# A change to a kernel

A Trainium2 kernel in raw Bass. Each change is traced through the code before it is run; then its result is given, and at the end why.

## The inputs

From the reference program:

~~~python
kernel_name = 'mk_xattn_ffn_d2_seqx_r8_82fae3'
~~~

The reference program's inputs, by name, type and shape:

~~~text
x: float32 [64, 128, 128]
ctx_1024: float32 [64, 120, 128]
L0_xattn_W: float32 [128, 128]
L0_xattn_b: float32 [128]
L0_ffn_gate_w: float32 [128, 8]
L0_ffn_sh_gate: float32 [128, 256]
L0_ffn_sh_up: float32 [128, 256]
L0_ffn_sh_down: float32 [256, 128]
L0_ffn_rt_gate: float32 [8, 128, 256]
L0_ffn_rt_up: float32 [8, 128, 256]
L0_ffn_rt_down: float32 [8, 256, 128]
L1_xattn_Wq: float32 [128, 128]
L1_xattn_bq: float32 [128]
L1_xattn_Wk: float32 [128, 128]
L1_xattn_bk: float32 [128]
L1_xattn_Wv: float32 [128, 128]
L1_xattn_bv: float32 [128]
L1_ffn_W_in: float32 [2040, 128]
L1_ffn_b_in: float32 [2040]
L1_ffn_W_out: float32 [128, 2040]
~~~

## The kernel

This version passes the check below. Parts that the changes do not touch are left out, as marked.

~~~python
from contextlib import ExitStack
import numpy as np
import concourse.bass as bass
from concourse import mybir
F32 = mybir.dt.float32
F32R = mybir.dt.float32r
BF16 = mybir.dt.bfloat16
I32 = mybir.dt.int32
ALU = mybir.AluOpType
ACT = mybir.ActivationFunctionType
AX = mybir.AxisListType
P = 128
B = 64
KEYS = 120
G = 4
NG = B // G
W = G * P
KW = G * KEYS
XB = 4
E = 8
# ... lines 21 to 23 left out
HGS = (8, 8)
G0 = (0, 8)
HG = HGS[0]
# ... lines 27 to 32 left out
HR = HRS[0]
MB, MT = HBS[0], HTILES[0]
QUADS = ((0, 4), (4, 4), (8, 4), (12, 4))
# ... lines 36 to 40 left out
def constants():
# ... lines 42 to 55 left out
    before = np.triu(np.ones((P, P), np.float32), 1) - 1.0
    rank = np.broadcast_to(np.arange(E, 0, -1, dtype=np.float32), (P, E))
    tile = np.broadcast_to(np.arange(MT, dtype=np.float32), (P, MT))
    pack = np.broadcast_to(float(E) ** (np.arange(MT, dtype=np.float32) % G), (P, MT))
# ... lines 60 to 62 left out
    return np.ascontiguousarray(np.concatenate([ident, inner, leaves, before, rank, tile, pack,
                                                *(k.reshape(P, -1) for k in keep)], 1).astype(np.float32))
C_ID, C_IN, C_LV, C_BEF = 0, P, 2 * P, 3 * P
C_RANK = 4 * P
C_TILE = C_RANK + E
C_PACK = C_TILE + MT
C_KEEP = C_PACK + MT
C_END = C_KEEP + E * B
def program(nc, x, ctx_kv, ctx_t, w0, b0, gate, sh_gate, sh_up, sh_down, rt_gate, rt_up, rt_down,
# ... lines 72 to 75 left out
    with ExitStack() as ctx:
# ... lines 77 to 89 left out
        before = sb("before", [P, P], BF16)
# ... lines 91 to 113 left out
        SCORE = sb("SCORE", [P, B])
# ... lines 115 to 131 left out
        class Cut:
            def __init__(self, start, end):
                self.at, self.end = start, end
            def take(self, name, n, parts=P, dt=F32):
                size = n if dt != BF16 else n // 2
                t = nc.alloc_sbuf_tensor_at(name, [parts, n], dt, offset=arena_base + 4 * self.at)
                self.at += -(-size // 8) * 8
                assert self.at <= self.end, name
# ... lines 140 to 142 left out
        def bank(i, n=512, parts=P):
            return PS[0:parts, 512 * i:512 * i + n]
# ... lines 145 to 156 left out
        xn2T_h, xn2T_l = (cut.take(n, W, dt=F32R) for n in ("xn2T_h", "xn2T_l"))
        GATE_hl = cut.take("GATE_hl", P, dt=F32R)
        xs = cut.two("xsa", W)
        cut = Cut(TREE_W // 2, TREE_W)
        late_rows = [cut.take(f"late_rows{i}", W) for i in range(XB)]
# ... lines 162 to 166 left out
        scatter_end = cut.at
# ... lines 168 to 175 left out
        LGT = cut.take("LGT", W)
# ... lines 177 to 222 left out
        w0_step, gate_step, gate_done = sem("w0_step"), sem("gate_step"), sem("gate_done")
# ... lines 224 to 226 left out
        (a_k0_ps, a_k0, a_k1_ps, a_k1, a_v_ps, a_v, a_st1, a_mv1, a_ve1, a_rs1, a_xn, a_xnT_ps, a_xnT,
         a_s_ps, a_max, a_exp, a_pT_ps, a_pT, a_pv_ps, a_rec, a_x1, a_st2, a_mv2, a_ve2, a_rs2, a_xn2, a_rows,
         a_x2T_ps, a_x2h, a_x2l, a_g_ps, a_gT, a_lgT_ps,
         a_lg) = (sem(n) for n in (
             "a_k0_ps", "a_k0", "a_k1_ps", "a_k1", "a_v_ps", "a_v", "a_st1", "a_mv1", "a_ve1", "a_rs1", "a_xn",
             "a_xnT_ps", "a_xnT", "a_s_ps", "a_max", "a_exp", "a_pT_ps", "a_pT", "a_pv_ps", "a_rec",
             "a_x1", "a_st2", "a_mv2", "a_ve2", "a_rs2", "a_xn2", "a_rows", "a_x2T_ps", "a_x2h", "a_x2l",
             "a_g_ps", "a_gT", "a_lgT_ps", "a_lg"))
        s_gu_ps, s_sil, s_act_d, s_y_ps, s_add, s_w_hi, s_w = (
            sem(n) for n in ("s_gu_ps", "s_sil", "s_act_d", "s_y_ps", "s_add", "s_w_hi", "s_w"))
        top_done, route_step, r_oh, r_cnt, r_read, scored, placed, routed, dve_passed, pool_passed = (
            sem(n) for n in ("top_done", "route_step", "r_oh", "r_cnt", "r_read", "scored", "placed", "routed",
                             "dve_passed", "pool_passed"))
        k_act, k_scaled, k_in, scattered = sem("k_act"), sem("k_scaled"), sems("k_in", XB), sems("scattered", XB)
        late_in, k_late = sems("late_in", XB), sem("k_late")
# ... lines 242 to 264 left out
        def rows_of(k):
            return late_rows[k - HG - XB] if k >= HG + XB else xs[k % XB]
        def all_scattered(eng, units):
            for v in range(XB):
                eng.wait_ge(scattered[v], 16 * G * len(range(v, units, XB)))
# ... lines 270 to 272 left out
        def first(g):
            return isinstance(g, int) and g == 0
        def below(g, n):
            return isinstance(g, int) and g < n
        def last(g, n):
            return isinstance(g, int) and g >= NG - n
# ... lines 279 to 285 left out
        ROUTES = {HG - 1: "choose0", HG: "choose0", HG + 2: "choose1", HG + 3: "count", NG + 1: "pack", NG + 2: "all"}
        SCATTER_FROM = HG + 4
        CALLS = [0, 6, 12, 18, 24, 30, 32]
        SCALED_IN = {HG + 4: (1, 2), HG + 5: (3,), HG + 6: (4, 5), HG + 7: (6,), HG + 8: (7,)}
        def phase_a(body):
            def stage(n):
                return n if 0 <= n < NG else None
            for f in range(NG + 3):
# ... lines 294 to 297 left out
        def turned_by_act(g):
            return HG + 1 <= g <= HG + 2
        def quad_of(m):
            return [q for q, (start, n) in enumerate(QUADS) if start <= m < start + n][0]
        def ends_quad(m):
            return m is not None and m + 1 in [start + n for start, n in QUADS]
        def half_of(q):
            return 0 if QUADS[q][0] < HG else 1
        V_POOL = HG + 4
        FIRST_EARLY = HR + 2
        def c_bank(h, n, b):
            return 7 if below(h, n) else b
        def phase_c(eng, body):
            body(0, 0, None)
            with eng.Fori(0, NG // 2 - 2) as i:
                body(2 * i + 1, 1, i)
                body(2 * i + 2, 0, i)
            for g in range(NG - 3, NG):
# ... lines 316 to 325 left out
        def _(sp):
            for u in range(2):
                sp.sem_inc(r_out[u], 16)
                sp.sem_inc(stored[u], 16)
            def load_group(g, u):
                sp.dma_start(by_tile(cols(X, g * W, W)),
                             x[bass.ds(g * G, G), :, :].rearrange("b s d -> s b d")).then_inc(x_in[u], 16)
                sp.dma_start(by_tile(ctxT[u], KEYS),
                             ctx_t[bass.ds(g * G, G), :, :].rearrange("b d s -> d b s")).then_inc(ct_in[u], 16)
            def load_context(g, u):
                sp.dma_start(by_tile(ctx_rows[u]),
                             ctx_kv[bass.ds(g * G, G), :, :].rearrange("b s d -> s b d")).then_inc(c_in[u], 16)
            load_group(0, 0)
            sp.wait_ge(w_att, 16 * len(ATT_W))
# ... lines 340 to 342 left out
            for dst, src in LATE_W:
                sp.dma_start(dst, src).then_inc(w_late, 16)
            sp.wait_ge(a_k1_ps, 1)
            load_group(2, 0)
            gate_up = WGU.rearrange("p (e n) -> p e n", e=E)
            def zero_slots(h, start):
                n = HTILES[h] // 2
                sp.dma_start(x_sorted[h][start * P:(start + n) * P, :].rearrange("(t p) d -> p t d", p=P),
                             zeros.unsqueeze(1).to_broadcast([P, n, P])).then_inc(zeroed, 16)
            def load_later(g):
# ... lines 353 to 358 left out
                if g == 7:
                    zero_slots(1, HTILES[1] // 2)
                if g == 8:
                    sp.dma_start(win_f, w_in).then_inc(w_tree, 16)
                if g == 9:
                    sp.dma_start(by_tile(wout_f), w_out.rearrange("(c i) h -> i c h", c=2 * TREES)).then_inc(w_tree, 16)
                if g == 10:
                    sp.dma_start(gate_up[:, :, 0:FI], rt_gate.rearrange("e h i -> h e i")).then_inc(w_exp, 16)
                if g == 11:
                    sp.dma_start(gate_up[:, :, FI:], rt_up.rearrange("e h i -> h e i")).then_inc(w_exp, 16)
                if g == 12:
                    sp.dma_start(by_tile(WD), rt_down.rearrange("e (c i) h -> i (e c) h", c=FC)).then_inc(w_exp, 16)
            def load_rows(k):
                v, i = k % XB, k // XB
                if k >= HG + XB:
                    sp.wait_ge(a_g_ps, NG)
                elif i:
                    sp.wait_ge(scattered[v], 16 * G * i)
                sp.wait_ge(a_rows, 16 * (k + 1))
                sp.dma_start(by_tile(rows_of(k)), rows2[k * G:(k + 1) * G, :, :].rearrange("b s d -> s b d")
                             ).then_inc(late_in[v] if k >= HG + XB else k_in[v], 16)
            def a_body(g):
                if g < NG - 2:
                    sp.wait_ge(a_pv_ps, g + 1)
                    load_context(g + 2, g % 2)
                if g < NG - 3:
                    sp.wait_ge(a_k1_ps, g + 2)
                    load_group(g + 3, (g + 1) % 2)
                sp.wait_ge(a_xn2, g + 1)
                sp.dma_start(rows2[g * G:(g + 1) * G, :, :].rearrange("b s d -> s b d"),
                             by_tile(xn2)).then_inc(a_rows, 16)
            sp.wait_ge(zero_done, 1)
            for g in range(NG):
                if g == HG:
                    for k in range(XB):
                        load_rows(k)
                if g == HG + 4:
                    load_rows(4)
                if g == HG + 5:
                    load_rows(5)
                    load_rows(6)
                if g == HG + 6:
                    load_rows(7)
                if g == HG + 7:
# ... lines 403 to 406 left out
            def r_load(r, u, h):
                sp.dma_start(by_tile(xs_in[u]),
                             slots(x_sorted, r, h)).then_inc(r_in[u], 16)
            def r_next(r, u, h):
                sp.wait_ge(r_xT_ps, r + 1)
                r_load(r + 2, u, h)
            all_scattered(sp, HG)
            sp.wait_ge(a_pv_ps, NG)
            r_load(0, 0, 0)
            r_load(1, 1, 0)
            for k in range(HG + 2, NG):
# ... lines 418 to 420 left out
            all_scattered(sp, NG)
            for r in range(HR - 2, NR - 2):
                r_next(r, r % 2, 1)
            with sp.Fori(0, NG // 2) as i:
                for u in range(2):
                    sp.wait_ge(t_res, 2 * i + u + 1)
                    sp.dma_start(out[bass.ds((2 * i + u) * G, G), :, :].rearrange("b s d -> s b d"),
                                 by_tile(res[u])).then_inc(stored[u], 16)
            for u in range(2):
                sp.wait_ge(stored[u], 16 * (NG // 2 + 1))
            sp.wait_ge(a_rows, 16 * NG)
            sp.wait_ge(zeroed, 16 * 4)
        @block.gpsimd
        def _(pool):
# ... lines 435 to 439 left out
            def rstd(s, g, mv_done, ve_done, rs_done):
                pool.wait_ge(mv_done, g + 1)
                pool.tensor_tensor(ve[:, s, :], mv[:, s, :, 1], eps[:, :], ALU.add).then_inc(ve_done, 1)
                pool.wait_ge(ve_done, g + 1)
                pool.tensor_tensor(rs[:, s, :], ve[:, s, :], neg_half[:, :], ALU.pow).then_inc(rs_done, 1)
            def scale(k):
                v = k % XB
                rows = by_tile(rows_of(k))
                pool.wait_ge(k_in[v], 16 * (k // XB + 1))
                pool.tensor_tensor(rows, rows,
                                   SCORE[:, k * G:(k + 1) * G].unsqueeze(2).to_broadcast([P, G, P]),
                                   ALU.mult).then_inc(k_scaled, 1)
# ... lines 452 to 463 stand in the diff
            def a_body(f, g, l, m, u, calls=(), route=None, rows=()):
                if f is not None:
                    rstd(0, f, a_mv1, a_ve1, a_rs1)
                if calls and calls[0] == 0:
                    pool.wait_ge(zeroed, 16 * 4)
                    pool.wait_ge(placed, 1)
                half = (len(calls) + 1) // 2
                for t in calls[:half]:
                    scatter(t, 0, HG)
                if g is not None and g < V_POOL:
                    pool.wait_ge(a_v, g + 1)
                    row = by_tile(cols(V, g * W, W))
                    pool.tensor_tensor(row, row, bvr[:, :].unsqueeze(1).to_broadcast([KEYS, G, P]),
                                       ALU.add).then_inc(a_vb, 1)
                if g is not None:
                    rstd(1, g, a_mv2, a_ve2, a_rs2)
                for t in calls[half:]:
                    scatter(t, 0, HG)
                if route == "count":
# ... lines 483 to 491 stand in the diff
            def gather(h, u, half):
                pool.tensor_copy(idx[:, u, :], cols(POS, h * G, G)).then_inc(c_idx, 1)
                pool.wait_ge(c_idx, h + 1)
                pool.sem_inc(pool_passed, 1)
                for j in range(G):
                    pool.indirect_dma_start(tile(ys[u], j), None, y_sorted[half],
                                            bass.IndirectOffsetOnAxis(ap=idx[:, u, j:j + 1], axis=0)
                                            ).then_inc(y_in[u], 16)
            all_scattered(pool, NG)
            for u in range(2):
                pool.wait_ge(r_out[u], 16 * (len(range(u, HR, 2)) + 1))
            gather(0, 0, 0)
# ... lines 504 to 518 left out
            with pool.Fori(0, HG // 2 - 2) as i:
                c_body(2 * i + 1, 1, 0)
                c_body(2 * i + 2, 0, 0)
            with pool.Fori(HG // 2 - 2, NG // 2 - 2) as i:
                c_body(2 * i + 1, 1, 1)
                c_body(2 * i + 2, 0, 1)
            for g in range(NG - 3, NG):
                c_body(g, g % 2, 1)
        @block.scalar
        def _(act):
            for weights, done in ((FIRST_W, w_id), (ATT_W, w_att)):
                for dst, src in weights:
                    act.dma_start(dst, src).then_inc(done, 16)
            def r_evac_x(r, u):
                act.wait_ge(r_xT_ps, r + 1)
                act.activation(xsT[u], bank(0), ACT.Copy).then_inc(r_xT, 1)
            def score(h):
                act.wait_ge(top_done, (2, 4)[h])
                act.activation(SCORE[:, B0[h]:B0[h] + HBS[h]], top[:, 0:HBS[h]], ACT.Sigmoid).then_inc(scored, 1)
            def scale(k):
                v = k % XB
                act.wait_ge(k_in[v], 16 * (k // XB + 1))
                for j in range(G):
                    i = act.activation(tile(xs[v], j), tile(xs[v], j), ACT.Identity,
                                       scale=SCORE[:, k * G + j:k * G + j + 1])
# ... lines 544 to 550 stand in the diff
                                       scale=SCORE[:, k * G + j:k * G + j + 1])
                i.then_inc(k_late, 1)
            def evac_keys(f):
                act.wait_ge(a_k1_ps, f + 1)
# ... lines 555 to 568 stand in the diff
                        act.wait_ge(a_pT_ps, g)
                        act.wait_ge(a_x1, g)
                    for j in range(G):
                        i = act.activation(tile(prob, j, KEYS), tile(bank(1, KW), j, KEYS), ACT.Exp,
                                           bias=nmax[:, j:j + 1], accum_out=ssum[:, j:j + 1])
                    i.then_inc(a_exp, 1)
                if first(g):
                    evac_keys(0)
                if l is not None:
                    act.wait_ge(a_x2T_ps, l + 1)
                    if not first(l):
                        act.wait_ge(a_g_ps, l)
                    act.activation(xn2T_h, bank(2), ACT.Copy).then_inc(a_x2h, 1)
                if f is not None:
                    act.wait_ge(a_k0_ps, f + 1)
                    act.activation(K0T, bank(0, KW), ACT.Copy).then_inc(a_k0, 1)
                    if g is not None and turned_by_act(g):
                        act.wait_ge(a_pT_ps, g + 1)
                        act.activation(probT, bank(1, W, KEYS), ACT.Copy).then_inc(a_pT, 1)
                    if route == "count":
                        act.wait_ge(r_cnt, 1)
                        act.activation(et(counts), by_tile(COUNTS_IN[0][1], E).rearrange("p t e -> p e t"), ACT.Copy)
                        act.activation(ahead, COUNTS_IN[0][0], ACT.Copy).then_inc(r_read, 1)
                        score(0)
                for k in rows:
                    scale(k)
# ... lines 595 to 600 stand in the diff
                        act.wait_ge(s_y_ps, l)
                    act.activation(s_act, PS[:, 4 * 512:6 * 512], ACT.Silu).then_inc(s_sil, 1)
                if f is not None and f < V_POOL:
                    act.wait_ge(a_v_ps, f + 1)
                    act.activation(cols(V, f * W, W), bank(3, W, KEYS), ACT.Copy).then_inc(a_v, 1)
                if f is not None and not first(f):
# ... lines 607 to 612 stand in the diff
                act.wait_ge(c_xnT_ps, h + 1)
                if not first(h):
                    act.wait_ge(c_s_ps, h)
                act.activation(xn3T, bank(c_bank(h, 2, 5)), ACT.Identity, bias=1.0).then_inc(c_xnT, 1)
            def c_softmax(h):
                act.wait_ge(c_shift, h + 1)
                act.activation(prob1, prob1, ACT.Exp, scale=SCALE).then_inc(c_exp, 1)
            def c_pT_evac(h):
                act.wait_ge(c_pT_ps, h + 1)
                if not first(h):
                    act.wait_ge(c_pv_ps, h)
                act.activation(prob1T, bank(c_bank(h, 1, 5), W, KEYS), ACT.Copy).then_inc(c_pT, 1)
            def c_x4_high(h):
                act.wait_ge(c_x4T_ps, h + 1)
                act.activation(x4T_h, bank(7), ACT.Copy).then_inc(c_x4h, 1)
            def r_silu(r, v):
                n = pair_tiles(r, v)
                act.wait_ge(r_gu_ps, 2 * r + v + 1)
                pair = by_tile(PS[:, 512 * (1 + 2 * v):512 * (1 + 2 * v + n)], 512)
                act.activation(by_tile(sg[v][:, 0:n * FI], FI), pair[:, :, 0:FI], ACT.Silu).then_inc(r_sg, 1)
            def r_evac_y(r, u, stores, h):
                act.wait_ge(r_y_ps, 2 * r + 2)
                act.wait_ge(r_out[u], 16 * (stores + 1))
                n = unit_tiles(r)
                act.activation(yo[u][:, 0:n * P], bank(6, n * P), ACT.Copy).then_inc(r_y, 1)
                act.wait_ge(r_y, r + 1)
                act.dma_start(slots(y_sorted, r, h, n),
                              by_tile(yo[u][:, 0:n * P])).then_inc(r_out[u], 16)
            def r_body(r, u, stores):
# ... lines 642 to 660 stand in the diff
            c_xnT_evac(1)
            def t_silu_high(g, p):
                q = TREES * g + p
                if not below(q, 2):
                    act.wait_ge(t_lo, 2 * q - 2)
                for c in range(2):
                    act.wait_ge(t_mask, 2 * q + c + 1)
                    act.activation(tile(sil[p % 2], c, W), bank(2 * (p % 2) + c), ACT.Silu,
                                   bias=b_in_c[:, 2 * p + c:2 * p + c + 1]).then_inc(t_silu, 1)
                if p == DVE_TREE:
                    return
                if not below(q, 2):
                    act.wait_ge(t_out, 2 * q - 2)
                for c in range(2):
                    act.wait_ge(t_silu, 2 * q + c + 1)
                    act.activation(tile(sil_h[p % 2], c, W), tile(sil[p % 2], c, W), ACT.Copy).then_inc(t_hi, 1)
            def t_acc_evac(g):
                act.wait_ge(t_out, 2 * TREES * (g + 1))
                if not first(g):
                    act.wait_ge(t_acc, g)
                act.activation(accT, bank(4), ACT.Copy).then_inc(t_accT, 1)
            def c_body(g, u, stores):
                for p in range(TREES):
                    if p == 6 and not last(g, 1):
                        c_x4_high(g + 1)
                    t_silu_high(g, p)
                    if p == 0 and not first(g):
# ... lines 688 to 697 left out
            t_acc_evac(NG - 1)
        @block.tensor
        def _(pe):
            def turn(dst, src, rows, n, signal):
                for j in range(G):
                    i = pe.transpose(dst[0:n, j * rows:(j + 1) * rows], tile(src, j, n), IDENT[0:rows, 0:rows])
                i.then_inc(signal, 1)
            def r_turn(r, u):
                pe.wait_ge(r_in[u], 16 * (r // 2 + 1))
                turn(bank(0), xs_in[u], P, P, r_xT_ps)
            def r_gate_up(q, v, r, u):
                pe.wait_ge(r_xT, r + 1)
                pe.wait_ge(r_w, q + 1)
                if not below(q, 2):
                    pe.wait_ge(r_act, q - 1)
                for t in range(pair_tiles(r, v)):
                    for n in range(2 * FC):
# ... lines 715 to 722 stand in the diff
                return i
            def a_count(h):
                if h == 0:
                    pe.wait_ge(cast_done, 1)
                    pe.wait_ge(ones_done, 1)
                    pe.wait_ge(s_add, HG + 1)
                pe.wait_ge(r_oh, h + 1)
                some = onehot_b[:, 0:HBS[h] * E]
                pe.matmul(COUNTS_IN[h][0], before[:, :], some, start=True, stop=True)
                if h:
                    pe.matmul(et(COUNTS_IN[h][1]), all_ones[:, :], some.rearrange("p (t e) -> p e t", e=E),
# ... lines 734 to 739 stand in the diff
                pe.matmul(PS[:, 512 * 5:512 * 5 + 1], WQC[:, :], bkc[:, :], start=True, stop=True).then_inc(m_ps, 1)
            def project_keys(f, u):
                pe.wait_ge(ct_in[u], 16 * (f // 2 + 1))
                if first(f):
                    pe.wait_ge(w0_step, 4)
                else:
                    pe.wait_ge(a_k1, f)
                pe.matmul(bank(0, KW), W0C[:, :], ctxT[u], start=True, stop=True).then_inc(a_k0_ps, 1)
            def a_body(f, g, l, m, u, calls=(), route=None, rows=()):
                if g is not None:
                    pe.wait_ge(a_xnT, g + 1)
                    pe.wait_ge(a_k0, g + 1)
                    if not first(g):
                        pe.wait_ge(a_x1, g)
                    for j in range(G):
                        i = pe.matmul(tile(bank(1, KW), j, KEYS), tile(xnT, j), tile(K0T, j, KEYS),
                                      start=True, stop=True)
                    i.then_inc(a_s_ps, 1)
                if first(g):
                    merge_weights()
                    pe.wait_ge(m_done, 1)
                    pe.matmul(bank(0, KW), WM[:, :], ctxT[0], start=True, stop=True).then_inc(a_k1_ps, 1)
                elif f is not None:
# ... lines 763 to 769 stand in the diff
                    s_down(0)
                if l is not None:
                    pe.wait_ge(a_xn2, l + 1)
                    pe.wait_ge(a_xnT, min(l + 2, NG))
# ... lines 774 to 788 stand in the diff
                    pe.wait_ge(a_x1, NG)
                    r_gate_up(0, 0, 0, 0)
                    r_turn(1, 1)
                if g is not None:
                    pe.wait_ge(a_exp, g + 1)
                    turn(bank(1, W, KEYS), prob, P, KEYS, a_pT_ps)
                if first(g):
                    project_keys(f, u)
                if l is not None:
                    if first(l):
                        pe.wait_ge(s_w, 1)
                    pe.wait_ge(a_x2h, l + 1)
                    for n in range(2 * FC):
                        w = slice(n * P, (n + 1) * P)
                        pe.matmul(bank(4 + n), SGU_l[:, w], xn2T_h, start=True, stop=False)
                        pe.matmul(bank(4 + n), SGU_h[:, w], xn2T_h, start=False, stop=False)
# ... lines 805 to 811 left out
                if route == "count":
                    pe.wait_ge(a_k0, f + 1)
                    a_count(0)
                if f is not None:
                    pe.wait_ge(a_xn, f + 1)
                    if first(f):
                        pe.wait_ge(w_id, 16 * len(FIRST_W))
                    else:
                        pe.wait_ge(a_xnT, f)
                    if l is not None:
                        pe.wait_ge(a_x2l, l + 1)
                    turn(bank(2), xn, P, P, a_xnT_ps)
                    if ends_quad(m):
                        pe.wait_ge(a_k0, f + 1)
                        pe.wait_ge(a_gT, m + 1)
# ... lines 827 to 832 stand in the diff
                    i.then_inc(s_gu_ps, 1)
                if f is not None:
                    if m is not None:
                        pe.wait_ge(s_add, m + 1)
                    if route == "count":
                        pe.wait_ge(r_read, 1)
                    if first(f):
                        pe.wait_ge(w_att, 16 * len(ATT_W))
                    for j in range(G):
                        i = pe.matmul(tile(bank(3, W, KEYS), j), tile(ctxT[u], j, KEYS), WV[:, :],
                                      start=True, stop=True)
                    i.then_inc(a_v_ps, 1)
                if f is not None and not first(f):
                    pe.wait_ge(a_k0, f + 1)
# ... lines 847 to 858 stand in the diff
                pe.wait_ge(c_xn3, h + 1)
                if below(h, 2) and h:
                    pe.wait_ge(c_x4l, h)
                turn(bank(c_bank(h, 2, 5)), xn_c, P, P, c_xnT_ps)
            def c_scores(h):
                pe.wait_ge(c_xnT, h + 1)
                for j in range(G):
                    i = pe.matmul(tile(bank(7, KW), j, KEYS), tile(xn3T, j), cols(KT, h * KW + j * KEYS, KEYS),
                                  start=True, stop=True)
                i.then_inc(c_s_ps, 1)
            def c_turn_prob(h):
                pe.wait_ge(c_exp, h + 1)
                turn(bank(c_bank(h, 1, 5), W, KEYS), prob1, P, KEYS, c_pT_ps)
            def c_values(h):
                pe.wait_ge(c_pT, h + 1)
                if first(h):
# ... lines 875 to 881 left out
            def c_turn_x4(h):
                pe.wait_ge(c_xn4, h + 1)
                turn(bank(7), xn_c, P, P, c_x4T_ps)
            pe.wait_ge(s_add, NG)
            pe.wait_ge(a_rows, 16 * NG)
# ... lines 887 to 893 left out
            def r_body(r, u, was, now=None, end=False):
# ... lines 895 to 897 left out
                if not first(r):
# ... lines 899 to 905 left out
                if isinstance(r, int):
                    if r == FIRST_EARLY + 3:
                        c_scores(0)
                    if r == FIRST_EARLY + 5:
                        c_values(0)
                    if r == FIRST_EARLY + 7:
                        c_turn_x4(0)
                if not first(r):
# ... lines 914 to 921 left out
            for r in range(1, NR - 1):
# ... lines 923 to 925 left out
                if r == FIRST_EARLY + 2:
                    c_turn_x(0)
                if r == FIRST_EARLY + 4:
# ... lines 929 to 951 left out
            def t_output(g, p):
                q = TREES * g + p
                if p == 0 and not first(g):
# ... lines 955 to 963 left out
            def c_body(g, u, stores):
                for p in range(TREES):
                    if p == 3 and not first(g):
                        pe.wait_ge(c_x3, g + 1)
                        pe.wait_ge(t_accT, g)
                        turn(bank(6), accT, P, P, t_acc)
                    if p + 1 < TREES:
                        t_logits(g, p + 1)
                    elif not last(g, 1):
# ... lines 973 to 988 left out
                    elif not first(g):
# ... lines 990 to 994 left out
            t_output(NG - 1, TREES - 1)
            pe.wait_ge(t_accT, NG)
            turn(bank(6), accT, P, P, t_acc)
        @block.vector
        def _(dve):
# ... lines 1000 to 1040 left out
            def split_gate():
                dve.wait_ge(w_late, 16 * len(LATE_W))
                dve.wait_ge(zero_done, 1)
                dve.tensor_copy(GATE_hl, zeros).then_inc(gate_step, 1)
                dve.wait_ge(gate_step, 1)
                dve.tensor_copy(GATE_hl[:, 0:E], GATE[:, :]).then_inc(gate_step, 1)
                dve.wait_ge(gate_step, 2)
                dve.tensor_tensor(GATE_hl[:, E:2 * E], GATE[:, :], GATE_hl[:, 0:E].bitcast(F32),
                                  ALU.subtract).then_inc(gate_done, 1)
            def take_logits(m, b):
                q = quad_of(m)
                n = QUADS[q][1]
                dve.wait_ge(a_lgT_ps, q + 1)
                src = bank(b).rearrange("p (j k x) -> p j k x", j=G, k=G)
                start = (QUADS[q][0] - G0[half_of(q)]) * G * E
                dst = LG[:, start:start + n * G * E].rearrange("p (k j e) -> p j k e", k=n, j=G)
                dve.tensor_copy(dst, src[:, :, 0:n, 0:E]).then_inc(lg_step, 1)
                dve.wait_ge(lg_step, q + 1)
                dve.tensor_tensor(dst, dst, src[:, :, 0:n, E:2 * E], ALU.add).then_inc(a_lg, 1)
# ... lines 1060 to 1070 left out
            def add_shared(m):
                if m is not None:
                    dve.wait_ge(s_y_ps, m + 1)
                    row = cols(X, m * W, W)
                    dve.tensor_tensor(row, row, bank(3), ALU.add).then_inc(s_add, 1)
            def a_body(f, g, l, m, u, calls=(), route=None, rows=()):
                if g is not None:
                    dve.wait_ge(a_s_ps, g + 1)
                    dve.tensor_reduce(nmax[:, :], by_tile(bank(1, KW), KEYS), AX.X, ALU.max,
                                      negate=True).then_inc(a_max, 1)
                if first(g):
                    take_merged()
                if l is not None:
                    if not first(l):
                        dve.wait_ge(a_x2T_ps, l)
                        dve.wait_ge(a_rows, 16 * l)
                    normalise(1, l, a_rs2, xn2, a_xn2)
                if f is not None:
# ... lines 1089 to 1095 stand in the diff
                    now = experts_of(dve, 0)
                    r_weights(0, 0, now)
                    r_weights(0, 1, now)
                if route == "pack":
                    a_choose(2)
                else:
                    add_shared(m)
                if g is not None:
                    if not turned_by_act(g):
                        dve.wait_ge(a_pT_ps, g + 1)
                        dve.tensor_copy(probT, bank(1, W, KEYS)).then_inc(a_pT, 1)
                    dve.wait_ge(a_exp, g + 1)
                    dve.reciprocal(srec[:, :], ssum[:, :]).then_inc(a_rec, 1)
                if l is not None:
                    dve.wait_ge(a_x2h, l + 1)
                    dve.tensor_tensor(xn2T_l, bank(2), xn2T_h.bitcast(F32), ALU.subtract).then_inc(a_x2l, 1)
                if first(f):
                    centre(w_id, w0_step, 1, W0, b0c, b0d, W0C)
                if f is not None:
                    if not first(f):
                        dve.wait_ge(a_xnT_ps, f)
                    normalise(0, f, a_rs1, xn, a_xn)
                if first(f):
                    centre(w_att, m_step, 0, WQT, bqc, bqd, WQC)
                if f is not None and ends_quad(m):
                    take_logits(m, 0)
                if g is not None:
# ... lines 1123 to 1125 left out
                        row = cols(X, g * W + j * P, P)
                        i = dve.scalar_tensor_tensor(out=row, in0=tile(bank(1), j), scalar=srec[:, j:j + 1],
                                                     in1=row, op0=ALU.mult, op1=ALU.add)
                    i.then_inc(a_x1, 1)
                    dve.wait_ge(a_x1, g + 1)
                    stats(1, g, a_st2, a_mv2)
                if f is not None and f >= V_POOL:
                    dve.wait_ge(a_v_ps, f + 1)
                    dve.tensor_tensor(by_tile(cols(V, f * W, W)), by_tile(bank(3, W, KEYS)),
                                      bvr[:, :].unsqueeze(1).to_broadcast([KEYS, G, P]), ALU.add).then_inc(a_v, 1)
                if route == "count":
                    dve.wait_ge(r_read, 1)
                    a_first_slots(0)
# ... lines 1139 to 1144 stand in the diff
                if route == "choose0":
                    choose_tops(0) if f == HG - 1 else choose_experts(0)
                if route == "choose1":
                    a_choose(1)
                if route == "count":
                    a_slots(0)
                if first(g):
                    cast_constants()
                    split_shared()
                    split_gate()
            steps = [0]
            def step(ins):
                steps[0] += 1
# ... lines 1158 to 1165 left out
            pack = c_rout[:, C_PACK - C_RANK:C_KEEP - C_RANK]
            keeps = [c_rout[:, C_KEEP - C_RANK + E * B0[h]:C_KEEP - C_RANK + E * (B0[h] + HBS[h])] for h in range(HALVES)]
            def quad_cols(q):
                start, n = (QUADS[q][0] - G0[half_of(q)]) * G, QUADS[q][1] * G
                return (n, *(a[:, start * E:(start + n) * E] for a in (LG[:, :], lead, onehot, onehot_b)),
                        top[:, start:start + n], best[:, start:start + n])
            def choose_tops(q):
# ... lines 1173 to 1175 left out
                if q == 2:
                    dve.wait_ge(scored, 1)
# ... lines 1178 to 1182 left out
            def choose_experts(q):
# ... lines 1184 to 1187 left out
                if QUADS[q][0] + QUADS[q][1] in (HG, NG):
# ... lines 1189 to 1215 left out
            def a_pack(h):
# ... lines 1217 to 1222 left out
                step(dve.tensor_tensor(ex, ex, pack[:, 0:n], ALU.mult))
# ... lines 1224 to 1233 left out
            def c_norm3(h):
                if not first(h):
                    dve.wait_ge(c_x4T_ps, 1 if below(h, 2) else h - 1)
                normalise(0, h, c_rs3, xn_c, c_xn3)
            def c_max_scores(h):
# ... lines 1239 to 1241 left out
                if not first(h):
# ... lines 1243 to 1245 left out
            def c_sums(h):
                dve.wait_ge(c_exp, h + 1)
                dve.tensor_reduce(ssum[:, :], by_tile(prob1, KEYS), AX.X, ALU.add).then_inc(c_sum, 1)
                dve.wait_ge(c_sum, h + 1)
                dve.reciprocal(srec[:, :], ssum[:, :]).then_inc(c_rec, 1)
            def c_attended(h):
                dve.wait_ge(c_rec, h + 1)
                dve.wait_ge(c_pv_ps, h + 1)
                for j in range(G):
                    row = cols(X, h * W + j * P, P)
                    i = dve.scalar_tensor_tensor(out=row, in0=tile(bank(c_bank(h, 1, 6)), j), scalar=srec[:, j:j + 1],
                                                 in1=row, op0=ALU.mult, op1=ALU.add)
                i.then_inc(c_x3, 1)
            def c_stats4(h):
                dve.wait_ge(c_x3, h + 1)
                stats(1, h, c_st4, c_mv4)
            def c_norm4(h):
                dve.wait_ge(c_xnT_ps, 1 if first(h) else NG if last(h, 1) else h + 2)
                normalise(1, h, c_rs4, xn_c, c_xn4)
            def c_x4_low(h):
                dve.wait_ge(c_x4h, h + 1)
                dve.tensor_tensor(x4T_l, bank(7), x4T_h.bitcast(F32), ALU.subtract).then_inc(c_x4l, 1)
            def r_mul(r, v):
                n = pair_tiles(r, v)
                dve.wait_ge(r_sg, 2 * r + v + 1)
                if not below(r, 1):
                    dve.wait_ge(r_y_ps, 2 * r + v - 1)
                pair = by_tile(PS[:, 512 * (1 + 2 * v):512 * (1 + 2 * v + n)], 512)
                dve.tensor_tensor(by_tile(ract[v][:, 0:n * FI], FI), by_tile(sg[v][:, 0:n * FI], FI), pair[:, :, FI:],
                                  ALU.mult).then_inc(r_act, 1)
# ... lines 1276 to 1285 stand in the diff
                r_mul(r, 0)
                return coming
            def r_second(r, coming):
                r_weights(r + 1, 1, coming)
                r_mul(r, 1)
            a_first_slots(1)
            coming = r_first(0)
            a_slots(1)
            r_second(0, coming)
            for r in range(1, NR - 1):
                if r == HR // 2:
                    a_pack(1)
                    dve.wait_ge(routed, 2)
                coming = r_first(r)
                if r == FIRST_EARLY + 1:
                    c_rows3(0)
# ... lines 1302 to 1308 stand in the diff
                if r == FIRST_EARLY:
                    split_trees_low(win_l, win_f, win_h)
                if r == FIRST_EARLY + 2:
                    split_trees_low(wout_l, wout_f, wout_h)
                if r == FIRST_EARLY + 3:
                    c_max_scores(0)
# ... lines 1315 to 1321 stand in the diff
            c_norm3(1)
            def t_decide(g, p):
                q = TREES * g + p
                dve.wait_ge(t_in, q + 1)
                if not below(q, 2):
                    dve.wait_ge(t_mask, 2 * q - 2)
                dve.tensor_scalar(dec[p % 2], bank(2 * (p % 2)), b_in_c[:, 2 * p:2 * p + 1], 0.0,
                                  ALU.add, ALU.is_gt).then_inc(t_dec, 1)
            def t_low(g, p):
                q = TREES * g + p
                if p == DVE_TREE:
                    if not first(g):
# ... lines 1334 to 1348 left out
            def c_body(g, u, stores):
                for p in range(TREES):
                    if p:
                        t_low(g, p - 1)
                    elif not first(g):
# ... lines 1354 to 1358 left out
                    elif not last(g, 1):
                        t_decide(g + 1, 0)
                    if p == 3 and not first(g):
                        t_result(g - 1, 1 - u, stores)
                    if not last(g, 1):
                        if p == 1:
                            c_max_scores(g + 1)
                        if p == 4:
                            c_attended(g + 1)
                            c_stats4(g + 1)
                        if p == 5:
                            c_norm4(g + 1)
# ... lines 1371 to 1377 left out
                    if p == 2 and not last(g, 1):
                        c_sums(g + 1)
            t_decide(0, 0)
            phase_c(dve, c_body)
            t_low(NG - 1, TREES - 1)
            t_result(NG - 1, 1, NG // 2 - 1)
# ... lines 1384 to 1414 left out
~~~

## The check

Each version is built for the chip and then run in the instruction-level simulator with its race detector on. The run must end, and the outputs must be finite and agree with the reference within bounds. A version can fail by a data race, a semaphore race, a deadlock, NaN or inf, wrong values, a read of memory that it has not written, or a refusal by the build. The simulator fills memory that was never written with NaN and refuses most reads of bytes that still belong to an earlier tile. The race detector takes semaphore waits and drains, with what follows from them, as order. Queue order serves between TensorE's matmuls and transposes, except in the row-tile case below; on another engine it does not order a compute instruction's write after an earlier compute instruction's read, whatever the distance. It also counts as data races, when nothing orders them, two engines on one PSUM bank and 32-partition quadrant, reads included; two matmuls from different row tiles of one tiling mode into one bank and quadrant; and two Pool instructions in which different Q7 cores both read or both write the same 16 partitions, the cores being counted from each operand's start partition. A wait on an engine's compute instruction covers its earlier compute instructions. Most reads of SBUF or PSUM bytes last written under another tensor's name are refused, padding included.

## Change 1, to the kernel above

~~~diff
--- before.py
+++ after.py
@@ -452,12 +452,12 @@
             def scatter(t, h, end):
                 k = t // G
                 v = k % XB
-                if 0 < k < HG:
+                if h:
+                    pool.wait_ge(k_late, k - HG + 1)
+                elif k:
                     pool.wait_ge(k_act, k)
-                elif k >= HG + XB:
-                    pool.wait_ge(k_late, k - HG - XB + 1)
                 else:
-                    pool.wait_ge(k_scaled, k - HG + 2 if h else 1)
+                    pool.wait_ge(k_scaled, 1)
                 pool.sem_inc(pool_passed, 1)
                 pool.indirect_dma_start(x_sorted[h], bass.IndirectOffsetOnAxis(ap=POS[:, t:t + 1], axis=0),
                                         tile(rows_of(k), t % G), None).then_inc(scattered[v], 16)
@@ -483,9 +483,6 @@
                     pool.wait_ge(scored, 1)
                     scale(0)
             phase_a(a_body)
-            pool.wait_ge(scored, 2)
-            for k in range(HG, HG + XB):
-                scale(k)
             pool.wait_ge(placed, 2)
             for t in range(B0[1], B):
                 scatter(t, 1, NG)
@@ -544,7 +541,10 @@
                 i.then_inc(k_act, 1)
             def scale_late(k):
                 act.wait_ge(scored, 2)
-                act.wait_ge(late_in[k % XB], 16)
+                if k < HG + XB:
+                    act.wait_ge(k_in[k % XB], 16 * (k // XB + 1))
+                else:
+                    act.wait_ge(late_in[k % XB], 16)
                 rows = rows_of(k)
                 for j in range(G):
                     i = act.activation(tile(rows, j), tile(rows, j), ACT.Identity,
@@ -555,14 +555,16 @@
                 if first(f):
                     act.wait_ge(m_done, 1)
                 act.activation(cols(KT, f * KW, KW), bank(0, KW), ACT.Identity, bias=bmc[:, :]).then_inc(a_k1, 1)
+            def take_gates(m):
+                q = quad_of(m)
+                at = (m - QUADS[q][0]) * 32
+                act.wait_ge(a_g_ps, m + 1)
+                if q and at == 0:
+                    act.wait_ge(a_lgT_ps, q)
+                act.activation(LGT[at:at + 32, :], bank(2, W, 32), ACT.Copy).then_inc(a_gT, 1)
             def a_body(f, g, l, m, u, calls=(), route=None, rows=()):
-                if m is not None:
-                    q = quad_of(m)
-                    at = (m - QUADS[q][0]) * 32
-                    act.wait_ge(a_g_ps, m + 1)
-                    if q and at == 0:
-                        act.wait_ge(a_lgT_ps, q)
-                    act.activation(LGT[at:at + 32, :], bank(2, W, 32), ACT.Copy).then_inc(a_gT, 1)
+                if m is not None and route != "all":
+                    take_gates(m)
                 if g is not None:
                     act.wait_ge(a_max, g + 1)
                     if not first(g):
@@ -595,6 +597,8 @@
                 if f is not None:
                     act.wait_ge(a_xnT_ps, f + 1)
                     act.activation(xnT, bank(2), ACT.Identity, bias=1.0).then_inc(a_xnT, 1)
+                if route == "pack":
+                    take_gates(l)
                 if l is not None:
                     act.wait_ge(s_gu_ps, l + 1)
                     if not first(l):
@@ -607,6 +611,7 @@
                     evac_keys(f)
                 if route == "all":
                     score(1)
+                    scale_late(HG)
                     r_evac_x(0, 0)
             phase_a(a_body)
             def c_xnT_evac(h):
@@ -642,19 +647,19 @@
                 r_silu(r, 0)
                 if r < NR - 1:
                     r_evac_x(r + 1, 1 - u)
-                if 1 <= r <= XB:
-                    scale_late(HG + XB + r - 1)
+                if HG + 1 + r < NG:
+                    scale_late(HG + 1 + r)
                 if r == FIRST_EARLY + 3:
                     c_xnT_evac(0)
                 if r == FIRST_EARLY + 4:
                     c_softmax(0)
                 if r == FIRST_EARLY + 5:
                     c_pT_evac(0)
-                if r == FIRST_EARLY + 7:
-                    c_x4_high(0)
                 r_silu(r, 1)
                 if r:
                     r_evac_y(r - 1, 1 - u, stores, 1 if r > HR else 0)
+                if r == FIRST_EARLY + 7:
+                    c_x4_high(0)
             for r in range(NR):
                 r_body(r, r % 2, (r - 1) // 2)
             r_evac_y(NR - 1, 1, NR // 2 - 1, 1)
@@ -715,8 +720,8 @@
                         i = pe.matmul(tile(bank(1 + 2 * v + t), n), tile(w_now[v], 2 * FC * t + n),
                                       tile(xsT[u], 2 * v + t), start=True, stop=True)
                 i.then_inc(r_gu_ps, 1)
-            def s_down(start, n=2):
-                for j in range(start, start + n):
+            def s_down(start):
+                for j in (start, start + 1):
                     for c in range(FC):
                         i = pe.matmul(tile(bank(3), j), s_act[:, c * W + j * P:c * W + (j + 1) * P],
                                       SD[:, c * P:(c + 1) * P], start=(c == 0), stop=(c == FC - 1))
@@ -734,6 +739,12 @@
                               start=True, stop=True).then_inc(r_cnt, 1)
                 else:
                     pe.matmul(COUNTS_IN[h][1], all_ones[:, :], some, start=True, stop=True).then_inc(r_cnt, 1)
+            def gates(l, f):
+                if first(l):
+                    pe.wait_ge(gate_done, 1)
+                pe.wait_ge(a_xnT, f + 1 if f is not None else NG)
+                pe.matmul(bank(2), GATE_hl, xn2T_h, start=True, stop=False)
+                pe.matmul(bank(2), GATE_hl, xn2T_l, start=False, stop=True).then_inc(a_g_ps, 1)
             def merge_weights():
                 pe.wait_ge(m_step, 4)
                 pe.matmul(bank(4, P), WKT[:, :], WQC[:, :], start=True, stop=True)
@@ -763,7 +774,8 @@
                     project_keys(f, u)
                 if route == "all":
                     pe.wait_ge(a_gT, NG)
-                    turn(bank(5), LGT, P, P, a_lgT_ps)
+                    pe.wait_ge(a_x1, NG)
+                    turn(bank(1), LGT, P, P, a_lgT_ps)
                 if m is not None:
                     pe.wait_ge(s_act_d, m + 1)
                     pe.wait_ge(a_v, min(m + 3, NG))
@@ -774,15 +786,12 @@
                     if not first(l):
                         pe.wait_ge(a_gT, l)
                     turn(bank(2), xn2, P, P, a_x2T_ps)
+                if m is not None:
+                    s_down(2).then_inc(s_y_ps, 1)
                 if route == "all":
-                    s_down(2, 1)
-                    a_count(1)
-                    s_down(3, 1).then_inc(s_y_ps, 1)
                     pe.wait_ge(a_k1, NG)
                     r_turn(0, 0)
-                elif m is not None:
-                    s_down(2).then_inc(s_y_ps, 1)
-                if route == "all":
+                    a_count(1)
                     pe.wait_ge(w_exp, 48)
                     pe.wait_ge(routed, 1)
                     first_experts.extend(experts_of(pe, 0))
@@ -827,6 +836,8 @@
                         turn(bank(0), LGT, P, P, a_lgT_ps)
                 if l is not None:
                     pe.wait_ge(a_x2l, l + 1)
+                    if route == "pack":
+                        gates(l, f)
                     for n in range(2 * FC):
                         w = slice(n * P, (n + 1) * P)
                         i = pe.matmul(bank(4 + n), SGU_h[:, w], xn2T_l, start=False, stop=True)
@@ -847,12 +858,8 @@
                     if ends_quad(m):
                         pe.wait_ge(a_lg, quad_of(m) + 1)
                     pe.matmul(bank(0, KW), WM[:, :], ctxT[u], start=True, stop=True).then_inc(a_k1_ps, 1)
-                if l is not None:
-                    if first(l):
-                        pe.wait_ge(gate_done, 1)
-                    pe.wait_ge(a_xnT, f + 1 if f is not None else NG)
-                    pe.matmul(bank(2), GATE_hl, xn2T_h, start=True, stop=False)
-                    pe.matmul(bank(2), GATE_hl, xn2T_l, start=False, stop=True).then_inc(a_g_ps, 1)
+                if l is not None and route != "pack":
+                    gates(l, f)
             first_experts = []
             phase_a(a_body)
             def c_turn_x(h):
@@ -1089,7 +1096,6 @@
                     dve.wait_ge(x_in[u], 16 * (f // 2 + 1))
                     stats(0, f, a_st1, a_mv1)
                 if route == "all":
-                    take_logits(m, 5)
                     a_choose(3)
                     dve.wait_ge(w_exp, 48)
                     dve.wait_ge(routed, 1)
@@ -1139,6 +1145,8 @@
                 if route == "pack":
                     add_shared(m)
                     a_pack(0)
+                if route == "pack":
+                    take_logits(l, 1)
                 if l is not None:
                     dve.wait_ge(s_sil, l + 1)
                     dve.tensor_tensor(s_act, s_act, PS[:, 6 * 512:8 * 512], ALU.mult).then_inc(s_act_d, 1)
@@ -1276,10 +1284,6 @@
             def c_rows3(h):
                 c_add_routed(h, h)
                 c_stats3(h)
-            def c_rows4(h):
-                c_sums(h)
-                c_attended(h)
-                c_stats4(h)
             def r_first(r):
                 coming = experts_of(dve, r + 1)
                 r_weights(r + 1, 0, coming)
@@ -1302,7 +1306,8 @@
                 if r == FIRST_EARLY + 2:
                     c_norm3(0)
                 if r == FIRST_EARLY + 6:
-                    c_norm4(0)
+                    c_attended(0)
+                    c_stats4(0)
                 r_second(r, coming)
                 if r == HR + 1:
                     split_trees_high()
@@ -1315,7 +1320,9 @@
                 if r == FIRST_EARLY + 4:
                     c_rows3(1)
                 if r == FIRST_EARLY + 5:
-                    c_rows4(0)
+                    c_sums(0)
+                if r == FIRST_EARLY + 6:
+                    c_norm4(0)
             r_mul(NR - 1, 0)
             r_mul(NR - 1, 1)
             c_x4_low(0)
~~~

### Trace

1. The hunks, in order.
- Pool `scatter`: second half waits `k_late >= k - HG + 1`; first half keeps `k_act`, `k_scaled`.
- Pool: `wait_ge(scored, 2)` and `scale(k)` for k = 8..11 removed.
- ACT `scale_late`: waits `k_in` for k < 12, else `late_in`.
- ACT: `take_gates(m)` factored out, skipped at "all" (bank 2, `LGT`, `a_g_ps`, `a_gT`, `a_lgT_ps`).
- ACT: `take_gates(l)` added at "pack".
- ACT: `scale_late(HG)` at "all".
- ACT `r_body`: `scale_late(9 + r)` for r = 0..6; `c_x4_high(0)` moved later (bank 7).
- PE `s_down` loses `n`.
- PE `gates(l, f)` factored out (bank 2).
- PE "all": `LGT` transpose goes to bank 1 after `a_x1 >= NG`.
- PE "all": `s_down(2)` whole, then `r_turn(0, 0)`, then `a_count(1)`.
- PE: `gates` early at "pack", late otherwise.
- DVE: `take_logits(m, 5)` removed from "all".
- DVE: `take_logits(l, 1)` added at "pack".
- DVE: `c_rows4` split into `c_sums`, `c_attended`, `c_stats4`; `c_norm4(0)` moved.

2. Stage numbers. The body of `phase_a` is left out. The loop runs f = 0..18. "all" is trip NG + 2 = 18. The old `take_logits(m, 5)` there follows `pe.wait_ge(a_gT, NG)` and serves the last quad, so m = 15 on trip 18. This gives m = f − 3, and `min(m + 3, NG)` agrees. `a_xnT >= min(l + 2, NG)` and `a_g_ps` being produced for l one trip before it is taken for m give l = f − 2, g = f − 1. On trip 17 ("pack"): f = None, g = None, l = 15, m = 14. On trip 18: only m = 15.

3. The new DVE wait. On trip 17 DVE reaches `take_logits(15, 1)`. `quad_of(15)` = 3, so it runs `dve.wait_ge(a_lgT_ps, 4)`. Who increments `a_lgT_ps`? `turn(bank(0), LGT, P, P, a_lgT_ps)` sits under `f is not None` and `ends_quad(m)`: m = 3, 7, 11 on trips 6, 10, 14, giving 1, 2, 3. The fourth increment is `turn(bank(1), LGT, P, P, a_lgT_ps)` under `route == "all"`, on PE's trip 18. So DVE holds inside its trip 17 until PE begins trip 18.

4. What DVE does after that wait on trip 17. It runs `dve.wait_ge(s_sil, 16)` and the multiply on `s_act` with `.then_inc(s_act_d, 1)`, which brings `s_act_d` to 16. Does PE need `s_act_d >= 16` before the fourth transpose? On trip 18 the order in the diff is `a_gT >= 16`, `a_x1 >= 16`, the transpose, and only then `if m is not None: pe.wait_ge(s_act_d, m + 1)`. The wait for 16 comes after the transpose. No cycle forms through `s_act_d`.

5. The two waits before the transpose. `a_x1` reaches 16 on DVE's trip 16 (g = 15), before trip 17. `a_gT` gets one increment per `take_gates`. Trips 3..17 give m = 0..14, which is 15 increments. `take_gates(15)` on ACT's trip 17 gives the 16th, and trip 18 skips it, so the total stays 16. That call waits `a_g_ps >= 16`; at = (15 − 12)·32 = 96, so it has no `a_lgT_ps` wait. It stands before `act.wait_ge(s_gu_ps, 16)`.

6. PE's trip 17 must finish. Its waits are:
- `s_act_d >= 15`, from DVE's trip 16.
- `a_v >= 16`, from trip 15.
- `a_xn2 >= 16`, from the top of DVE's trip 17.
- `a_xnT >= 16`, from trip 15.
- `a_gT >= 15`, from the top of ACT's trip 17, needing `a_g_ps >= 15` from PE's trip 16.
- `a_x2h >= 16`, from ACT's trip 17, before `take_gates(15)`.
- `a_x2l >= 16`, from DVE's `xn2T_l` subtract, which precedes the new `take_logits`.

Lines 805 to 811 are left out. DVE's steps ahead of the new wait are `a_choose(2)`, `add_shared(14)` (`s_y_ps >= 15`, PE trip 17 early) and `a_pack(0)`, all in their old order. Every printed wait is met, so PE reaches the transpose.

7. Bank 2 for the early `gates(15)`. Its readers are ACT's copy to `xn2T_h` and DVE's subtract. `pe.wait_ge(a_x2l, l + 1)` directly precedes the call, and DVE's subtract itself waited `a_x2h`. The open accumulations are in banks 4 to 7, so `start=True` on bank 2 clears none of their bits. Afterwards `r_gate_up(0, 0, ...)` writes banks 1 and 2; bank 2's read by `take_gates(15)` is covered by `a_gT >= NG`.

8. Bank 1, before the transpose. The last reader is DVE's `scalar_tensor_tensor` for g = 15, covered by `a_x1 >= NG`. That wait also covers the earlier reads by ACT through `a_exp` and `a_pT`.

9. Bank 1, after the transpose. `r_gate_up(0, 0, 0, 0)` on trip 18 writes `bank(1 + 2*v + t)` = banks 1 and 2, while `take_logits(15, 1)` reads bank 1 twice. Is the write ordered after both reads? PE waits `s_act_d >= 16` on trip 18 before `s_down(0)`. DVE increments that on the instruction issued after both reads, and a wait on an engine's compute instruction covers its earlier compute instructions. `r_w` closes it a second time.

10. `LG` written on trip 17. The destination for q = 3 starts at (12 − 8)·4·8 = 128, length 128. Quad 2 occupies 0..127, read by `a_choose(2)` earlier on the same trip, so the two are disjoint. The first-half readers of 128..255 belong to "choose1" on trip 10; `a_lgT_ps >= 4` follows PE waits on later DVE increments, which cover them. `a_choose(3)` now begins right after the trip-17 tail. The lines of `choose_tops` that wait on this path are left out. In the old order the add also preceded it on the same engine, where an explicit wait on `a_lg` was needed, and that wait is unchanged.

11. `a_count(1)` moved after `s_down(2)` and `r_turn(0, 0)`. It waits `r_oh >= 2` from `a_choose(3)` on DVE's trip 18, which needs nothing later from PE. The banks of `COUNTS_IN[1]` are left out. The old code ran it between writes to bank 3 and before the write to bank 0. It now follows both, with ACT's `r_evac_x(0, 0)` reading bank 0 unordered against it. For h = 0, `pe.wait_ge(a_k0, f + 1)`, `s_add` and the `r_read` wait before the bank 3 matmul point to banks 0 or 3. For h = 1 those banks would have been overwritten by `r_turn` before DVE's read, or would have collided with the `s_down` results, so the printed old order excludes them. A bank among 4 to 7 is covered by `s_act_d >= 16`.

12. Scaling moved to ACT. `k_late` counts: k = 8 gives 1, k = 9..15 (r = 0..6) give 2..8, and `scatter` waits k − 7. The `k_in` values are k = 8..11: 16·3 = 48, the third load of slot v. SP loads k = 10..15 after `r_load(0)` and `r_load(1)`, waiting on first-half scatters, `a_g_ps` and `a_rows`, none behind ACT's trip 18. `r_next` for r < HR − 2 sits in left-out lines 418 to 420, before `all_scattered(sp, NG)`; HR is left out. ACT reaches `scale_late(15)` at r = 6, after `r_evac_x(7)`, which needs unit 7 loaded. If HR ≤ 7, unit 7 is second-half and loads only after all scatters, which is a cycle. The old code scaled k = 15 at r = 4 after `r_evac_x(5)`, which bounds HR ≥ 6. With 32 tiles plus expert padding at 4 tiles per unit, HR ≥ 8, which closes it.

13. The scale reads `SCORE` after `act.wait_ge(scored, 2)`, met by ACT's own `score(1)`. Pool's removed `scored` wait is implied through `k_late`.

14. Phase c tail. `c_sums(0)` at +5 needs `c_exp` from ACT at +4. `c_attended(0)` at +6 needs `c_values(0)` at PE's +5. `c_norm4(0)` ends DVE's +6, ahead of PE's `c_turn_x4(0)` at +7. `c_values(0)` writes bank 7, and its next writer `c_turn_x4(0)` waits `c_xn4`, which follows `c_attended`. `c_x4_high(0)` later within the same trip only delays `c_x4h`.

15. Weighing. No cycle or unordered access follows from the printed lines. The riskiest new access is the bank 1 overwrite by `r_gate_up(0, 0, 0, 0)` against `take_logits(15, 1)`, closed by `pe.wait_ge(s_act_d, m + 1)`. The remaining doubt lies in `COUNTS_IN[1]` and HR. The forecast is a pass.

Verdict before the run: it passes the check (chance of passing: 72 in 100).

### Result

The version failed with a data race.

~~~text
RaceCondition: Single-core race (core 0)
WRITE(late_rows0_62) without proper synchronization with prior op READ(SGU_h_55) which is PE instruction #773, but this WRITE is only synchronized with PE instructions through #772. The current op is SDMA packets on HWDGE queue of SP (qSPDynamicHW) engines 0,1,2,3,4,5,6,7,8,9,10,11,12,13,14,15 (#94 on engine 0).
Prior Instruction I-3633 :  PE Matmult out=[dt.float32@PS_set+2048:[[4096, 128], [1, 512]]] in=[dt.float32r@xn2T_l_58_set:[[512, 128], [1, 512]], dt.float32r@SGU_h_55_set:[[512, 128], [1, 128]]] start_tensor_calc=False stop_tensor_calc=True tile_size=(128, 128) tile_position=(0, 0) 
Current Instruction I-304 :  SP DMACopy wait:S[a_rows]>=208 out=[dt.float32@late_rows0_62_set:[[512, 128], [128, 4], [1, 128]]] in=[dt.float32@rows2_set+786432:[[128, 128], [16384, 4], [1, 128]]] queue=qSPDynamicHW mode=Copy oob_is_err=True cce_op=AluOpType.bypass single_packet=False ant_dge_precooked=True  update:S[late_in0]+=16
~~~

## Trying a fix

`S[a_rows]>=208` is 16·13, and `late_in0` and offset 786432 = 12·4·16384 agree: the write is `load_rows(12)` into `late_rows0`. The read is PE #773, `SGU_h` with `xn2T_l` into bank 4 (PS+2048), n = 0 of the closing gate-up loop. The two tensors share arena bytes. SP's guard is `sp.wait_ge(a_g_ps, NG)`. Formerly the sixteenth `a_g_ps` followed that loop on trip 17. The change runs `gates(l, f)` at "pack" before it, so the wait reaches only #772 and leaves every matmul of the loop uncovered. SP needs a count from the loop's end: `i.then_inc(s_gu_ps, 1)` fires once per l, sixteen times. Waiting there serves `load_rows(12)` to `load_rows(15)` alike and keeps the early gates. No other printed wait uses the sixteenth `a_g_ps` as the loop's end.

~~~diff
--- before.py
+++ after.py
@@ -372,5 +372,5 @@
                 v, i = k % XB, k // XB
                 if k >= HG + XB:
-                    sp.wait_ge(a_g_ps, NG)
+                    sp.wait_ge(s_gu_ps, NG)
                 elif i:
                     sp.wait_ge(scattered[v], 16 * G * i)
~~~

`s_gu_ps >= 16` follows the last `SGU_h` matmul and, through PE's order, both gate matmuls, so the four late loads gain the coverage they had before. Reaching 16 needs nothing from these loads, and the old sixteenth `a_g_ps` came later on PE, so no new cycle appears. The remaining risk is a fault that this race hid: the left-out bank of `COUNTS_IN[1]`, the load order against ACT's scaling, or the phase c tail. Chance of passing: 82 in 100.

The patched version passed the check.

The run confirms the new wait and shows no second fault; the patched version was not run on a chip. The patch cures the fault: it gives the loads the order that the `SGU_h` reads require. It gives up only the overlap of the late loads with the closing gate-up loop, where the race lay. The early `gates(l, f)` and the rest of the change stay, and the printed code shows no second place to mend.

## Why change 1 failed

The deciding rule is the check's: a wait on an engine's compute instruction covers that instruction and the engine's earlier compute instructions, never later ones. Before the change, the place of the gate matmuls at the end of PE's trip protected these reads.

A chip is exposed too. The Trainium skill, "Trainium Architecture — The Big Picture", says engines synchronize only through semaphores, so the DMA may overwrite weights still being read; no chip run shows whether it lands early enough.

The trace in hindsight. Step 7, "Bank 2 for the early `gates(15)`", checked what the moved matmuls write and never listed who waits on the increment that moved with them. Step 12 reached the waiter, "waiting on first-half scatters, `a_g_ps` and `a_rows`, none behind ACT's trip 18", but asked only whether the wait is met. It did not ask whether the wait still guarded the same reads.

The allocation of `SGU_h` is left out, so the exact pair was not printed. Three printed things showed the risk: `late_rows` taken from a restarted `Cut`, a load into it held until `a_g_ps` reaches NG, and the closing loop's reads of `SGU_h` and `xn2T_l`, which went from before that increment to after it.

Step 15's "No cycle or unordered access follows from the printed lines" is therefore too strong. Its "The remaining doubt lies in `COUNTS_IN[1]` and HR" is false: the fault lay in the arena bytes that the late loads overwrite. Step 10's "that wait is unchanged" and step 12's HR ≥ 8 rested on unprinted lines; the patched version passes with both places untouched.

To carry over. When a change moves a semaphore's increment earlier on its engine, or moves an instruction from before an increment to after it, list every waiter, the engines that issue DMAs included. Then check which instructions now fall after the increment, and whether what follows the wait still needs them finished and has no other order after them. Look hardest at waits that release a write into reused arena space.
